# A change to a kernel

A Trainium2 kernel in Tile for eight cores. Each change is traced through the code before it is run; then its result is given, and at the end why.

## The reference

~~~python
import numpy as np
import jax
import jax.numpy as jnp
def _softmax(x, axis=-1):
    return jax.nn.softmax(x, axis=axis)
def _gelu(x):
    return jax.nn.gelu(x, approximate=True)
def _silu(x):
    return jax.nn.silu(x)
def _sigmoid(x):
    return jax.nn.sigmoid(x)
def _layernorm(x, axis=-1, eps=1e-05):
    m = jnp.mean(x, axis=axis, keepdims=True)
    v = jnp.var(x, axis=axis, keepdims=True)
    return (x - m) / jnp.sqrt(v + eps)
def _scatter_add(tgt, idx, src, axis=0):
    return tgt.at[idx].add(src)
def _segment_sum(src, seg, n):
    return jax.ops.segment_sum(src, seg, n)
kernel_name = 'mk_adj_preln_d1_adj_r2_a31870'
def setup_float32(seed: int=0):
    np.random.seed(seed)
    _w = jnp.asarray
    def _rec_inputs():
        import jax
        import jax.numpy as jnp
        _gk = jax.random.key(0)
        x = -0.001547 + 1.001 * jax.random.normal(jax.random.fold_in(_gk, 1), (1354, 64), jnp.float32)
        _w = (1.0 + jnp.arange(1354, dtype=jnp.float32)) ** (-0.5)
        _w = _w / _w.mean()
        _pij = jnp.clip(0.0118168 * _w[:, None] * _w[None, :], 0.0, 1.0)
        _a = jax.random.uniform(jax.random.fold_in(_gk, 2), (1354, 1354)) < _pij
        _a = jnp.logical_or(_a, jnp.eye(1354, dtype=bool))
        _af = _a.astype(jnp.float32)
        _af = _af * jax.random.uniform(jax.random.fold_in(_gk, 3), (1354, 1354), jnp.float32, 0.05, 1)
        adj = _af
        return (x, adj)
    x, adj = _rec_inputs()
    def _L0_gnn_setup():
        import jax, jax.numpy as jnp
        import numpy as np
        def _laplacian(A):
            d = jnp.sum(A, axis=-1)
            dinv = 1.0 / jnp.sqrt(d)
            return A * dinv[:, None] * dinv[None, :]
        def _poly(A, theta):
            t = jax.nn.sigmoid(theta)
            N = A.shape[-1]
            P = jnp.eye(N, dtype=A.dtype)
            seg = P
            for i in range(theta.shape[0]):
                seg = seg @ A
                P = P + seg * t[i]
            return P
        key = jax.random.key(0)
        k1, k2, k3, k4 = jax.random.split(key, 4)
        N, DIN, DOUT, K_CHEB = (2048, 64, 64, 2)
        return {'x': jax.random.normal(k1, (N, DIN), dtype=jnp.float32), 'A': jax.random.uniform(k2, (N, N), dtype=jnp.float32), 'theta': jax.random.normal(k3, (K_CHEB,), dtype=jnp.float32), 'W': jax.random.normal(k4, (DOUT, DIN), dtype=jnp.float32) / np.float32(np.sqrt(DIN)), 'b': jnp.zeros((DOUT,), dtype=jnp.float32), 'k': 4}
    _L0_gnn_all = _L0_gnn_setup()
    _L0_gnn_in = {k: v for k, v in _L0_gnn_all.items() if k in ('theta', 'W', 'b')}
    del _L0_gnn_all
    return {'x': x, 'adj': adj, 'L0_gnn_theta': _L0_gnn_in['theta'], 'L0_gnn_W': _L0_gnn_in['W'], 'L0_gnn_b': _L0_gnn_in['b']}
def reference_float32(x, adj, L0_gnn_theta, L0_gnn_W, L0_gnn_b):
    import jax
    import jax.numpy as jnp
    def _L0_gnn_ref(x, A, theta, W, b, k):
        import jax, jax.numpy as jnp
        import numpy as np
        def _laplacian(A):
            d = jnp.sum(A, axis=-1)
            dinv = 1.0 / jnp.sqrt(d)
            return A * dinv[:, None] * dinv[None, :]
        def _poly(A, theta):
            t = jax.nn.sigmoid(theta)
            N = A.shape[-1]
            P = jnp.eye(N, dtype=A.dtype)
            seg = P
            for i in range(theta.shape[0]):
                seg = seg @ A
                P = P + seg * t[i]
            return P
        S = _laplacian(A)
        S = _poly(S, theta)
        S = _laplacian(S)
        rank = jnp.argsort(jnp.argsort(-S, axis=-1), axis=-1)
        mask = jnp.where(rank < k, jnp.float32(1.0), jnp.float32(0.0))
        S = S * mask
        x = S @ x
        return x @ W.T + b
    h = jnp.maximum(_layernorm(x, axis=-1), 0.0)
    x = x + _L0_gnn_ref(h, adj, L0_gnn_theta, L0_gnn_W, L0_gnn_b, 4)
    return x
_drawn_inputs = setup_float32
def setup_float32(seed=0):
    import zlib
    import numpy as np
    out = dict(_drawn_inputs(seed))
    spreads = {'L0_gnn_b': (0.0, 0.1)}
    factors = {'L0_gnn_theta': 64.0}
    for name, (base, spread) in spreads.items():
        noise = np.random.default_rng([zlib.crc32(name.encode()), seed]).standard_normal(out[name].shape)
        drawn = base * np.exp(spread * noise) if base else spread * noise
        out[name] = jnp.asarray(drawn.astype(out[name].dtype))
    for name, factor in factors.items():
        out[name] = (out[name] * factor).astype(out[name].dtype)
    return out
def setup_inputs():
    return {k: jnp.asarray(v).astype(jnp.bfloat16) for k, v in setup_float32(0).items()}
def reference(**inputs):
    out = reference_float32(**{k: v.astype(jnp.float32) for k, v in inputs.items()})
    return jax.tree.map(lambda v: v.astype(jnp.bfloat16), out)
~~~

## The kernel

This version passes the check below.

~~~python
import numpy as np
import ml_dtypes
import concourse.bass as bass
from concourse import mybir
F32 = mybir.dt.float32
BF = mybir.dt.bfloat16
AL = mybir.AluOpType
AF = mybir.ActivationFunctionType
AX = mybir.AxisListType
N = 1354
NT = 11
B2 = 1018
KP = [128] * 8 + [112] * 3
BC = [512, 512, 330]
ZO = [0, 512, 768, 1024, 1226]
ZW = [512, 256, 256, 202, 128]
NEG = -(1.0 - 2.0 ** -22)
SWD = [256, 256, 224]
def input_shard_spec():
    return {}
def kernel(tc, ins, outs):
    nc = tc.nc
    x, A, theta, W, b = (ins[k] for k in ("x", "adj", "L0_gnn_theta", "L0_gnn_W", "L0_gnn_b"))
    out = outs[0]
    bf = ml_dtypes.bfloat16
    e2 = np.zeros((42, 98 + 336), np.float32)
    for i in range(42):
        e2[i, 98 + 112 * (i // 14) + i % 14] = 1.0
    e2_tab = nc.inline_tensor(e2.astype(bf), name="e2_tab")
    with tc.sbuf_pool(name="sb", bufs=1) as sb, tc.psum_pool(name="ps", bufs=1) as ps, tc.manual_schedule():
        def T(shape, dt, name):
            return sb.tile(shape, dt, name=name)
        def bank(name, tag, dt=F32):
            return ps.tile([128, 512 if dt == F32 else 1024], dt, name=name, tag=tag)
        Ac1 = T([128, N], BF, "Ac1")
        T2f = T([128, N], BF, "T2f")
        At = [T([128, NT, BC[i]], BF, f"At{i}") for i in range(3)]
        IB = T([128, 128], BF, "IB")
        E2 = T([106, 224], BF, "E2")
        SW = T([106, 106], F32, "SW")
        th = T([128, 2], BF, "th")
        t = T([128, 2], F32, "t")
        bb = T([128, 64], BF, "bb")
        Wn = T([64, 64], BF, "Wn")
        xo = T([128, 2, 64], BF, "xo")
        zl = T([128, 128], BF, "zl")
        on = T([128, 128], BF, "on")
        zr = T([128, 512], BF, "zr")
        KD = T([128, NT], F32, "KD")
        V2 = T([128, NT], BF, "V2")
        Q2 = T([128, 3, 2], BF, "Q2")
        QA = T([128, 8, 2], BF, "QA")
        qb2 = T([106, 736], F32, "qb2")
        g = T([128, NT, 64], BF, "g")
        YG1 = T([128, 8, 64], BF, "YG1")
        YG2 = T([112, 3, 64], BF, "YG2")
        own_d = T([128, 2], F32, "own_d")
        d1h = T([128, 3], F32, "d1h")
        eps = T([128, 1], F32, "eps")
        d2s = T([106, 1], F32, "d2s")
        dum = T([128, 1], F32, "dum")
        ee = T([128, 2], F32, "ee")
        nth = T([128, 2], F32, "nth")
        jnk = T([128, N], BF, "jnk")
        jnk2 = T([42, N], BF, "jnk2")
        qb = T([128, N], F32, "qb")
        Z1 = T([128, N + 32], F32, "Z1")
        Z2 = T([106, 736], F32, "Z2")
        def own1(src, c0, c1, i):
            return src[0:1024, c0:c1].rearrange("(p c) d -> p c d", c=8)[:, bass.ds(i, 1), :].rearrange(
                "p c d -> p (c d)")
        def own2(src, c0, c1, i):
            v = src[B2:N, c0:c1].rearrange("(t c p) d -> t c p d", t=3, c=8)
            return v[:, bass.ds(i, 1), :, :].rearrange("t c p d -> t (c p) d")
        def ktile(ap, s):
            if s < 8:
                return ap[:, 0:1024].rearrange("p (a c) -> p c a", c=8)[:, s, :]
            return ap[:, B2 + 112 * (s - 8):B2 + 112 * (s - 7)]
        hist = []
        def dma(depth, out_, in_, eng=None):
            i = (eng or nc.sync).dma_start(out=out_, in_=in_)
            if depth and len(hist) >= depth:
                tc.add_manual_dep(i.ins, hist[-depth].ins.name, mybir.DependencyInfo(
                    mybir.DependencyClass.Sync, mybir.DependencyReason.DATA), reason="pace loads")
            hist.append(i)
        def after(op):
            tc.add_manual_dep(hist[-1].ins, op.ins.name, mybir.DependencyInfo(
                mybir.DependencyClass.Sync, mybir.DependencyReason.DATA), reason="pace loads")
        def load(depth, s0, s1, i, eng=None):
            p = KP[s0]
            c0, c1 = 512 * i, 512 * i + BC[i]
            if s0 < 8:
                src = A[0:1024, c0:c1].rearrange("(a c) d -> a c d", c=8)[:, s0:s1, :]
            else:
                r = B2 + 112 * (s0 - 8)
                src = A[r:r + 112 * (s1 - s0), c0:c1].rearrange("(s a) d -> a s d", a=112)
            dma(depth, At[i][0:p, s0:s1, :], src, eng)
        nc.vector.memset(IB[:], 0.0)
        nc.vector.memset(zr[:], 0.0)
        nc.vector.memset(dum[:], 1.0)
        nc.vector.memset(ee[:], float(np.e))
        nc.vector.memset(KD[:, 8:NT], 1.0)
        nc.vector.memset(eps[:], 1e-5)
        nc.vector.memset(d2s[:], 0.0)
        nc.vector.memset(own_d[:], 1.0)
        nc.gpsimd.memset(zl[:], 0.0)
        nc.gpsimd.dma_start(out=th[:], in_=theta[:].unsqueeze(0).broadcast_to([128, 2]))
        nc.gpsimd.affine_select(out=IB[:], in_=IB[:], compare_op=AL.not_equal, fill=1.0, base=0,
                                pattern=[[-1, 128]], channel_multiplier=1)
        nc.vector.memset(Z2[:], 0.0)
        nc.vector.memset(qb2[:], 0.0)
        nc.vector.memset(SW[:], 0.0)
        nc.vector.memset(E2[:], 0.0)
        pidv = nc.vector.partition_id()
        for arm in tc.SwitchCoreId([mybir.EngineType.SP, mybir.EngineType.Pool], n=512):
            me = arm.logical % 8
            nc.gpsimd.dma_start(out=xo[:, 0, :], in_=own1(x, 0, 64, me))
            nc.gpsimd.dma_start(out=xo[0:42, 1, :], in_=own2(x, 0, 64, me))
            nc.sync.dma_start(out=Ac1[:, 0:1024], in_=own1(A, 0, 1024, me))
            nc.sync.dma_start(out=T2f[0:42, :], in_=own2(A, 0, N, me))
            nc.sync.dma_start(out=Ac1[:, 1024:N], in_=own1(A, 1024, N, me))
            for s in range(4):
                load(0, s, s + 1, 0)
            nc.sync.dma_start(out=T2f[64:106, 0:N - 4], in_=own2(A, 4, N, me))
            hist.clear()
        with tc.collective(replica_groups=[list(range(8))], sems=7,
                           shared_outs=[KD[:], V2[:], Q2[:], QA[:], g[:], YG1[:], YG2[:]]) as cc:
            sem = cc.sems
            def gather(i, o1, o2, K1, K2, K):
                i1 = cc.remote_dma_broadcast_einops(K1, o1, remote_sem=sem[i], repeat="R p f -> S p R f")
                i2 = cc.remote_dma_broadcast_einops(K2, o2, remote_sem=sem[i],
                                                    repeat="R (t p) f -> S (R p) t f", sizes={"p": 14})
                cc.wait_inc(sem[i], i1 + i2, acquire=[K[:]])
            nc.gpsimd.tensor_scalar(out=nth[:], in0=th[:], scalar1=-1.0, scalar2=88.0, op0=AL.mult, op1=AL.min)
            nc.gpsimd.tensor_tensor(out=nth[:], in0=ee[:], in1=nth[:], op=AL.pow)
            U1 = [bank(f"U1_{i}", f"u1_{i}") for i in range(2)] + [None, bank("U1_2", "u1_2")]
            U2 = [bank(f"U2_{i}", f"u2_{i}") for i in range(3)]
            for u, w in ((U1[0], 512), (U2[0], 256), (U1[1], 512), (U2[1], 256), (U2[2], 256), (U1[3], 512)):
                nc.tensor.matmul(u[:, 0:w], zl[:], zr[:, 0:w], start=True, stop=True, skip_group_check=True)
            def warm(n, w=512, i=3):
                for _ in range(n):
                    nc.tensor.matmul(U1[i][:, 0:w], zl[:], zr[:, 0:w], start=True, stop=True, skip_group_check=True)
            warm(1, 256)
            nc.scalar.activation(dum[:], dum[:], AF.Abs_reciprocal_sqrt)
            AT = T([128, NT, 170], BF, "AT")
            pA = bank("pA0", "A", BF)
            pB = bank("pB0", "B", BF)
            def rowsum(j, src, acc):
                return nc.vector.tensor_scalar(out=j, in0=src, scalar1=1.0, scalar2=0.0, op0=AL.mult, op1=AL.add,
                                        accum_out=acc)
            stt = T([128, 2, 6], F32, "stt")
            mv = T([128, 2, 2], F32, "mv")
            rs = T([128, 2], F32, "rs")
            hh = T([128, 2, 64], BF, "hh")
            hT = T([128, 256], BF, "hT")
            WT = T([128, 64], BF, "WT")
            go = T([128, 2, 64], BF, "go")
            xb = T([128, 2, 64], F32, "xb")
            PO = [128, 42]
            rdo = T([128, 2], F32, "rdo")
            sd = T([128, 2], F32, "sd")
            al = T([128, 2], F32, "al")
            ga = T([128, 2], F32, "ga")
            nc.scalar.activation(jnk[:, 0:448], Ac1[:, 0:448], AF.Identity, accum_out=d1h[:, 2:3])
            rowsum(jnk[:, 448:1024], Ac1[:, 448:1024], d1h[:, 0:1])
            r2 = nc.scalar.activation(jnk[:, 1024:N], Ac1[:, 1024:N], AF.Identity, accum_out=d1h[:, 1:2])
            rowsum(jnk2[:], T2f[0:42, :], own_d[0:42, 1:2])
            nc.vector.scalar_tensor_tensor(out=own_d[:, 0:1], in0=d1h[:, 0:1], scalar=d1h[:, 2:3], in1=d1h[:, 1:2],
                                           op0=AL.add, op1=AL.add)
            gather(0, own_d[:, 0:1], own_d[0:42, 1:2], KD[:, 0:8].unsqueeze(2), KD[0:112, 8:NT].unsqueeze(2), KD)
            for s in range(8):
                nc.tensor.transpose(pA[:, s * 128:(s + 1) * 128], ktile(Ac1[:], s), IB[:])
            pC = bank("pC0", "u1_2", BF)
            for s in range(8, NT):
                tc_ = nc.tensor.transpose(pC[0:112, (s - 8) * 128:(s - 7) * 128], ktile(Ac1[:], s), IB[:])
                gate = tc_ if s == 8 else gate
            for s in range(NT):
                nc.tensor.transpose(pB[0:KP[s], s * 42:(s + 1) * 42], ktile(T2f[0:42, :], s), IB[0:42, 0:42])
            load(0, 4, 5, 0)
            after(gate)
            for s in range(5, NT):
                load(6, s, s + 1, 0)
            for s0, s1 in ((0, 1), (1, 2), (2, 3), (3, 4), (4, 5), (5, 6), (6, 7), (7, 8), (8, 10), (10, 11)):
                load(6, s0, s1, 1)
            for s0, s1 in ((0, 2), (2, 4), (4, 6), (6, 8), (8, 10), (10, 11)):
                load(5, s0, s1, 2)
            def feat(r):
                p = PO[r]
                nc.vector.bn_stats(out=stt[0:p, r, :], in_=xo[0:p, r, :])
                nc.vector.bn_aggr(out=mv[0:p, r, :], in_=stt[0:p, r, :])
                nc.vector.tensor_scalar(out=hh[0:p, r, :], in0=xo[0:p, r, :], scalar1=mv[0:p, r, 0:1], scalar2=0.0,
                                        op0=AL.subtract, op1=AL.max)
            def pre1(i):
                nc.scalar.activation(U1[i][:, 0:ZW[i]], Ac1[:, ZO[i]:ZO[i] + ZW[i]], AF.Identity, scale=t[:, 0:1])
            def pre2(i):
                if i < 2:
                    for lo in (0, 64):
                        nc.scalar.activation(
                            U2[i][lo:lo + 42, 0:256].rearrange("p (a c) -> p a c", c=4),
                            T2f[lo:lo + 42, 512 * i:512 * i + 512].rearrange("p (a c) -> p a c", c=8)[:, :, 0:4],
                            AF.Identity, scale=t[lo:lo + 42, 0:1])
                else:
                    nc.scalar.activation(U2[i][0:42, 0:224], T2f[0:42, B2:1242], AF.Identity, scale=t[0:42, 0:1])
                    nc.scalar.activation(U2[i][64:106, 2:224], T2f[64:106, 1128:1350], AF.Identity,
                                         scale=t[64:106, 0:1])
            nc.scalar.copy(AT[:, 0:4, 42:170], pA[:, 0:512].rearrange("p (s c) -> p s c", c=128))
            nc.scalar.copy(AT[:, 4:8, 42:170], pA[:, 512:1024].rearrange("p (s c) -> p s c", c=128))
            nc.vector.tensor_scalar_add(nth[:], nth[:], 1.0)
            nc.vector.tensor_copy(AT[0:112, 8:NT, 42:170], pC[0:112, 0:384].rearrange("p (s c) -> p s c", c=128))
            nc.vector.reciprocal(t[:], nth[:])
            nc.vector.memset(AT[0:6, 8, 42:170], 0.0)
            nc.vector.tensor_copy(AT[:, 0:8, 0:42], pB[:, 0:336].rearrange("p (s c) -> p s c", c=42))
            rd = T([128, NT], F32, "rd")
            V1 = T([128, NT], BF, "V1")
            rdt = T([128, NT], F32, "rdt")
            nc.scalar.activation(V1[:], KD[:], AF.Abs_reciprocal_sqrt)
            nc.vector.tensor_copy(AT[0:112, 8:NT, 0:42], pB[0:112, 336:462].rearrange("p (s c) -> p s c", c=42))
            nc.vector.reciprocal(rd[:], KD[:])
            nc.vector.memset(AT[0:6, 8, 0:42], 0.0)
            nc.gpsimd.tensor_scalar_mul(rdt[:], rd[:], t[:, 1:2])
            def diag(i):
                lo, hi = ((0, 64), (64, 96), (96, 128))[i]
                v = U1[i][:, 0:ZW[i]].rearrange("p (a c) -> p a c", c=8)[lo:hi, :, bass.ds(pidv, 1)].rearrange(
                    "p a c -> p (a c)")
                nc.vector.scalar_tensor_tensor(out=v, in0=IB[lo:hi, lo:hi], scalar=own_d[lo:hi, 0:1], in1=v,
                                               op0=AL.mult, op1=AL.add)
            warm(2, i=1)
            def matvec(V, nm, tag):
                s_ = bank(nm, tag)
                for c, o in ((0, 42), (1, 0)):
                    for s in (0, 1, 2, 3, 4, 5, 6, 7, 9, 10, 8):
                        p = KP[s]
                        nc.tensor.matmul(s_[:, c:c + 1], AT[0:p, s, o:o + 128], V[0:p, s:s + 1],
                                         start=(s == 0), stop=(s == 8))
                return s_
            L = T([128, NT, 170], BF, "L")
            def lscale(s, eng, two=False):
                p = KP[s]
                if two:
                    eng.tensor_scalar(out=L[0:p, s, :], in0=AT[0:p, s, :], scalar1=rd[0:p, s:s + 1],
                                      scalar2=t[0:p, 1:2], op0=AL.mult, op1=AL.mult)
                elif eng is nc.scalar:
                    nc.scalar.activation(L[0:p, s, :], AT[0:p, s, :], AF.Identity, scale=rdt[0:p, s:s + 1])
                else:
                    eng.tensor_scalar_mul(L[0:p, s, :], AT[0:p, s, :], rdt[0:p, s:s + 1])
            def main1(i, ks):
                for s in ks:
                    nc.tensor.matmul(U1[i][:, 0:ZW[i]], L[0:KP[s], s, 42:170],
                                     At[ZO[i] // 512][0:KP[s], s, ZO[i] % 512:ZO[i] % 512 + ZW[i]],
                                     start=False, stop=(s == NT - 1), skip_group_check=True)
            def main2(i, ks):
                for s in ks:
                    p = KP[s]
                    kw = dict(start=False, stop=(s == NT - 1), skip_group_check=True)
                    if i < 2:
                        v = At[i][0:p, s, :].rearrange("p (a c) -> p a c", c=8)
                        nc.tensor.matmul(U2[i][0:42, 0:256], L[0:p, s, 0:42], v[:, :, 0:4], **kw)
                        nc.tensor.matmul(U2[i][64:106, 0:256], L[0:p, s, 0:42], v[:, :, 4:8], **kw)
                    else:
                        nc.tensor.matmul(U2[i][0:42, 6:168], L[0:p, s, 0:42], At[2][0:p, s, 0:162], **kw)
                        nc.tensor.matmul(U2[i][64:106, 56:224], L[0:p, s, 0:42], At[2][0:p, s, 162:330], **kw)
            pre1(0)
            lscale(0, nc.vector, True)
            lscale(1, nc.vector, True)
            nc.vector.reciprocal(rdo[:], own_d[:])
            mv1 = matvec(V1, "mv1", "A")
            lscale(2, nc.vector)
            Vo = T([128, 2], BF, "Vo")
            be = T([128, 2], F32, "be")
            nc.vector.tensor_mul(Vo[:], mv1[:, 0:2], rdo[:])
            gather(1, Vo[:, 0:1], Vo[0:42, 1:2], V2[:, 0:8].unsqueeze(2), V2[0:112, 8:NT].unsqueeze(2), V2)
            for s, e in ((3, 1), (4, 0), (5, 0), (6, 1)):
                lscale(s, nc.scalar if e else nc.vector)
            main1(0, range(0, 7))
            nc.gpsimd.dma_start(out=Wn[:], in_=W[:, :])
            nc.gpsimd.dma_start(out=d2s[64:106, :], in_=own_d[0:42, 1:2])
            for s, e in ((7, 0), (8, 0), (9, 1), (10, 0)):
                lscale(s, nc.scalar if e else nc.vector)
            nc.scalar.activation(sd[:], own_d[:], AF.Abs_reciprocal_sqrt)
            nc.vector.tensor_mul(sd[:], sd[:], own_d[:])
            nc.vector.tensor_scalar_mul(ga[:], sd[:], t[:, 0:1])
            nc.vector.tensor_scalar_mul(al[:], sd[:], t[:, 1:2])
            nc.vector.tensor_mul(be[:], mv1[:, 0:2], ga[:])
            nc.vector.tensor_add(be[:], be[:], own_d[:])
            pre1(1)
            pre2(0)
            diag(1)
            nc.vector.tensor_copy(d2s[0:42, :], own_d[0:42, 1:2])
            mv2 = matvec(V2, "mv2", "B")
            qo = T([128, 2], F32, "qo")
            Qo = T([128, 2, 2], BF, "Qo")
            for r in range(2):
                nc.scalar.activation(qo[:, r:r + 1], mv2[:, r:r + 1], AF.Abs_reciprocal_sqrt, scale=al[:, r:r + 1],
                                     bias=be[:, r:r + 1])
                with nc.allow_low_precision("high part of a two-part value"):
                    nc.vector.tensor_copy(Qo[:, r, 0:1], qo[:, r:r + 1])
                nc.vector.tensor_sub(Qo[:, r, 1:2], qo[:, r:r + 1], Qo[:, r, 0:1])
            inc = cc.remote_dma_broadcast_einops(QA[:], Qo[:, 0, :], remote_sem=sem[2], repeat="R p f -> S p R f")
            cc.wait_inc(sem[2], inc, acquire=[QA[:]])
            inc = cc.remote_dma_broadcast_einops(Q2[0:112, :, :], Qo[0:42, 1, :], remote_sem=sem[6],
                                                 repeat="R (t p) f -> S (R p) t f", sizes={"p": 14})
            cc.wait_inc(sem[6], inc, acquire=[Q2[:]])
            pidg = nc.gpsimd.partition_id()
            for o, a, c in ((0, 0, 0), (64, 168, 56)):
                nc.gpsimd.dma_start(out=E2[o:o + 42, c:c + 168], in_=e2_tab[:, bass.ds(98 + a - pidg * 14, 168)])
            pre2(1)
            main1(0, range(7, NT))
            pre2(2)
            nc.vector.memset(hT[:], 0.0)
            nc.vector.memset(WT[:], 0.0)
            feat(0)
            feat(1)
            for r in range(2):
                nc.scalar.activation(rs[0:PO[r], r:r + 1], mv[0:PO[r], r, 1:2], AF.Abs_reciprocal_sqrt, bias=eps[0:PO[r], :])
            nc.vector.memset(on[:], 1.0)
            diag(0)
            def qcopy(i, pq):
                nc.scalar.copy(qb[:, 512 * i:512 * i + BC[i]], pq[:, 0:BC[i]])
                c0 = 256 * i
                if i < 2:
                    v = qb[:, 512 * i:512 * i + 512].rearrange("p (a c) -> p a c", c=8)
                    for lo, c in ((0, 0), (64, 4)):
                        nc.gpsimd.tensor_copy(qb2[lo:lo + 42, c0:c0 + 256].rearrange("p (a c) -> p a c", c=4),
                                              v[lo:lo + 42, :, c:c + 4])
                else:
                    nc.gpsimd.tensor_copy(qb2[0:42, c0 + 6:c0 + 168], qb[0:42, 1024:1186])
                    nc.gpsimd.tensor_copy(qb2[64:106, c0 + 56:c0 + 224], qb[64:106, 1186:N])
            def expand01():
                pq = [bank("pq0", "A"), bank("pq1", "B")]
                for s in range(8):
                    for h in range(2):
                        for i in range(2):
                            r = slice(64 * i, 64 * i + 64)
                            nc.tensor.matmul(pq[i][:].rearrange("p (a c) -> p c a", c=8)[:, s, :],
                                             QA[r, s, h:h + 1].broadcast_to([64, 128]), IB[r, r],
                                             start=(h == 0), stop=(h == 1))
                return pq
            def expand2(tag):
                pq = bank("pq2", tag)
                for s in range(8, NT):
                    a = 6 if s == 8 else 0
                    c = B2 + 112 * (s - 8) + a - 1024
                    for h in range(2):
                        nc.tensor.matmul(pq[:, c:c + 112 - a], Q2[0:112, s - 8, h:h + 1].broadcast_to([112, 128]),
                                         IB[0:112, a:112], start=(h == 0), stop=(h == 1))
                return pq
            c2 = T([106, 48], F32, "c2")
            m2 = c2[:, 0:24].rearrange("p (a b) -> p a b", b=8)
            f1 = T([128, 8], F32, "f1")
            f2 = T([106, 8], F32, "f2")
            def zmul1(i):
                c0, c1 = ZO[i], ZO[i] + ZW[i]
                nc.vector.tensor_mul(Z1[:, c0:c1], U1[i][:, 0:ZW[i]], qb[:, c0:c1])
            def zmax1(i):
                nc.vector.max(out=Z1[:, N + 8 * i:N + 8 * i + 8], in_=Z1[:, ZO[i]:ZO[i] + ZW[i]])
            def zmul2(i):
                c0, w = 256 * i, SWD[i]
                nc.vector.tensor_mul(Z2[:, c0:c0 + w], U2[i][0:106, 0:w], qb2[:, c0:c0 + w])
            def zmax2(i):
                nc.vector.max(out=m2[:, i, :], in_=Z2[:, 256 * i:256 * i + SWD[i]])
            M1 = T([128, N], BF, "M1")
            M2 = T([106, 736], BF, "M2")
            MT1 = T([128, NT, 128], BF, "MT1")
            MT2 = T([128, 6, 106], BF, "MT2")
            R2 = T([106, 736], BF, "R2")
            D2 = T([106, 106], BF, "D2")
            R1 = T([128, 336], BF, "R1")
            S1 = T([128, 336], BF, "S1")
            D1 = T([128, 128], BF, "D1")
            nf1 = T([128, 1], F32, "nf1")
            nf2 = T([106, 1], F32, "nf2")
            def mask(Mt, Zt, f, c0, c1):
                nc.vector.scalar_tensor_tensor(out=Mt[:, c0:c1], in0=Zt[:, c0:c1], scalar=f[:, 3:4],
                                               in1=Zt[:, c0:c1], op0=AL.is_ge, op1=AL.mult)
            main2(0, range(0, NT))
            pf = bank("pf", "u1_2", BF)
            nc.tensor.transpose(pf[0:64, 0:128], hh[:, 0, :], IB[:])
            nc.tensor.transpose(pf[0:64, 128:170], hh[0:42, 1, :], IB[0:42, 0:42])
            nc.tensor.transpose(pf[0:64, 192:256], Wn[:], IB[0:64, 0:64])
            nc.scalar.copy(hT[0:64, 0:170], pf[0:64, 0:170])
            nc.scalar.copy(WT[0:64, :], pf[0:64, 192:256])
            pq = expand01()
            pq2 = expand2("u1_2")
            pg = pq2[:, 330:458]
            nc.tensor.matmul(pg[:, 0:64], hT[:, 0:128], WT[:], start=True, stop=True)
            nc.tensor.matmul(pg[:, 64:128], hT[:, 128:256], WT[:], start=True, stop=True)
            qcopy(0, pq[0])
            qcopy(1, pq[1])
            zmul1(0)
            zmul2(0)
            zmax1(0)
            zmax2(0)
            nc.vector.scalar_tensor_tensor(out=U2[2][0:106, 0:224], in0=E2[:], scalar=d2s[:], in1=U2[2][0:106, 0:224],
                                           op0=AL.mult, op1=AL.add)
            main1(1, range(NT))
            U1[3] = bank("U1_2b", "u1_0")
            main2(1, range(0, NT))
            nc.scalar.activation(go[:, 0, :], pg[:, 0:64], AF.Identity, scale=rs[:, 0:1])
            nc.scalar.activation(go[0:42, 1, :], pg[0:42, 64:128], AF.Identity, scale=rs[0:42, 1:2])
            qcopy(2, pq2)
            nc.gpsimd.tensor_copy(SW[0:42, 64:106], IB[0:42, 0:42])
            nc.gpsimd.tensor_copy(SW[64:106, 0:42], IB[64:106, 64:106])
            nc.gpsimd.dma_start(out=bb[:], in_=b[:].unsqueeze(0).broadcast_to([128, 64]))
            U1[2] = bank("U1_1b", "u2_0")
            pre1(2)
            diag(2)
            zmul1(1)
            zmul2(1)
            zmax2(1)
            U1.append(bank("U1_3", "u2_1"))
            pre1(3)
            pre1(4)
            nc.gpsimd.tensor_tensor(out=xb[:, 0, :], in0=xo[:, 0, :], in1=bb[:], op=AL.add)
            nc.gpsimd.tensor_tensor(out=xb[0:42, 1, :], in0=xo[0:42, 1, :], in1=bb[0:42], op=AL.add)
            gather(3, go[:, 0, :], go[0:42, 1, :], g[:, 0:8, :], g[0:112, 8:NT, :], g)
            nc.gpsimd.memset(g[0:6, 8, :], 0.0)
            main2(2, range(NT))
            zmul2(2)
            zmax2(2)
            zmax1(1)
            main1(2, range(0, 9))
            s_ = bank("sw", "B")
            nc.tensor.matmul(s_[0:106, 0:24], SW[:], c2[:, 0:24], start=True, stop=True)
            main1(2, range(9, NT))
            nc.vector.tensor_copy(c2[:, 24:48], s_[0:106, 0:24])
            nc.vector.max(out=f2[:], in_=c2[:])
            zmul1(2)
            nc.gpsimd.tensor_scalar_mul(nf2[:], f2[:, 3:4], NEG)
            nc.gpsimd.tensor_scalar(out=M2[:, 512:736], in0=Z2[:, 512:736], scalar1=f2[:, 3:4], scalar2=f2[:, 3:4],
                                    op0=AL.is_ge, op1=AL.mult)
            nc.gpsimd.tensor_scalar(out=D2[:], in0=IB[0:106, 0:106], scalar1=f2[:, 3:4], scalar2=0.5, op0=AL.mult,
                                    op1=AL.mult)
            nc.scalar.activation(R2[:], Z2[:], AF.Relu, bias=nf2[:])
            nc.scalar.activation(M2[:, 0:512], Z2[:, 0:512], AF.Sign, bias=nf2[:])
            zmax1(2)
            def rs_trans(pm, ks, D, n, ones, parts=(0, 1)):
                q = len(ks)
                o = pm[:, 0:q * 128].rearrange("p (s c) -> p s c", c=128)[:, :, 0:n]
                if ones and 0 in parts:
                    nc.tensor.matmul(o, on[0:n, :], D[:].unsqueeze(1).broadcast_to([n, q, n]), start=True, stop=False,
                                     skip_group_check=True)
                for h in parts:
                    for j, (a, b, p) in enumerate(ks):
                        nc.tensor.matmul(o[0:p, j, :], (a, b)[h], (IB, D)[h][0:n, 0:n],
                                         start=(not ones and h == 0 and j == 0), stop=(h == 1), skip_group_check=True)
            pms = []
            def mtrans2():
                for lo, hi, tag in ((4, 6, "u2_2"), (0, 2, "A"), (2, 4, "u1_2")):
                    pm = bank(f"pm2_{lo}", tag)
                    ks = []
                    for k in range(lo, hi):
                        if k < 4:
                            v = [X[:, 0:512].rearrange("p (a c) -> p c a", c=4)[:, k, :] for X in (R2, M2)]
                        else:
                            v = [X[:, 512 + 112 * (k - 4):624 + 112 * (k - 4)] for X in (R2, M2)]
                        ks.append((v[0], v[1], 128 if k < 4 else 112))
                    rs_trans(pm, ks, D2 if lo < 4 else IB, 106, lo < 4)
                    pms.append(pm)
            def mevac2(h):
                lo, hi, p = ((4, 6, 112), (0, 2, 128), (2, 4, 128))[h]
                nc.scalar.copy(MT2[0:p, lo:hi, :],
                               pms[h][0:p, 0:(hi - lo) * 128].rearrange("p (s c) -> p s c", c=128)[:, :, 0:106])
            main1(3, range(0, NT))
            main1(4, range(0, NT))
            zmul1(3)
            zmax1(3)
            mtrans2()
            mevac2(0)
            zmul1(4)
            nc.vector.max(out=f1[:], in_=Z1[:, ZO[4]:N + 32])
            def mask1(k0, k1):
                if k0 == 8:
                    nc.vector.scalar_tensor_tensor(out=M1[:, 1024:N], in0=Z1[:, 1024:N], scalar=f1[:, 3:4],
                                                   in1=Z1[:, 1024:N], op0=AL.is_ge, op1=AL.mult)
                    return
                z = Z1[:, 0:1024].rearrange("p (a c) -> p a c", c=8)[:, :, k0:k1]
                m = M1[:, 0:1024].rearrange("p (a c) -> p a c", c=8)[:, :, k0:k1]
                nc.vector.scalar_tensor_tensor(out=m, in0=z, scalar=f1[:, 3:4], in1=z, op0=AL.is_ge, op1=AL.mult)
            y1 = bank("y1", "B")
            y2 = bank("y2", "u1_1")
            prods = [(4, 0, 8), (4, 64, 9), (5, 0, 9), (5, 64, 10)]
            prods += [(k, o, k + (4 if o else 0)) for k in range(4) for o in (0, 64)]
            yo1 = T([128, 64], BF, "yo1")
            yo2 = T([42, 64], BF, "yo2")
            yt2 = T([42, 64], F32, "yt2")
            first1 = [True]
            def ymm1(ss, last=False):
                for s in ss:
                    nc.tensor.matmul(y1[:, 0:64], MT1[0:KP[s], s, :], g[0:KP[s], s, :], start=first1[0],
                                     stop=(last and s == ss[-1]))
                    first1[0] = False
            def trans1(tag, ss):
                pm = bank(f"pm1_{ss[0]}", tag, BF)
                for k, s in enumerate(ss):
                    nc.tensor.transpose(pm[0:KP[s], k * 128:(k + 1) * 128], ktile(M1[:], s), IB[:])
                return pm
            def evac1(pm, ss, eng):
                p = KP[ss[0]]
                d, v = MT1[0:p, ss[0]:ss[-1] + 1, :], pm[0:p, 0:len(ss) * 128].rearrange("p (s c) -> p s c", c=128)
                if eng is nc.scalar:
                    nc.scalar.copy(d, v)
                else:
                    nc.vector.tensor_copy(d, v)
            nc.gpsimd.tensor_scalar(out=S1[:], in0=Z1[:, B2:N], scalar1=f1[:, 3:4], scalar2=None, op0=AL.is_ge)
            mask1(0, 3)
            mask1(3, 6)
            mask1(6, 8)
            mevac2(1)
            nc.scalar.activation(nf1[:], f1[:, 3:4], AF.Identity, scale=-1.0)
            mevac2(2)
            nc.scalar.activation(R1[:], Z1[:, B2:N], AF.Relu, bias=nf1[:])
            nc.scalar.activation(D1[:], IB[:], AF.Identity, scale=f1[:, 3:4])
            for k, (c, o, s) in enumerate(prods):
                nc.tensor.matmul(y2[0:42, 0:64], MT2[0:KP[s], c, o:o + 42], g[0:KP[s], s, :], start=(k == 0),
                                 stop=(k == len(prods) - 1))
            pmA = trans1("u2_0", (0, 1, 2))
            evac1(pmA, (0, 1, 2), nc.scalar)
            nc.scalar.activation(yt2[:], y2[0:42, 0:64], AF.Identity, scale=qo[0:42, 1:2])
            pm = bank("pm1_8", "u1_0")
            kc = [(R1[:, 112 * k:112 * k + 112], S1[:, 112 * k:112 * k + 112], 112) for k in range(3)]
            rs_trans(pm, kc, D1, 128, False, (0,))
            pmB = trans1("u2_1", (3, 4, 5))
            evac1(pmB, (3, 4, 5), nc.vector)
            rs_trans(pm, kc, D1, 128, False, (1,))
            nc.scalar.copy(MT1[0:112, 8:NT, :], pm[0:112, 0:384].rearrange("p (s c) -> p s c", c=128))
            pmC = trans1("A", (6, 7))
            evac1(pmC, (6, 7), nc.vector)
            nc.gpsimd.tensor_tensor(out=yo2[:], in0=yt2[:], in1=xb[0:42, 1, :], op=AL.add)
            i2 = cc.remote_dma_broadcast_einops(YG2[:], yo2[:], remote_sem=sem[4],
                                                repeat="R (t p) f -> S (R p) t f", sizes={"p": 14})
            ymm1((0, 1, 2))
            ymm1((3, 4, 5))
            ymm1((8, 9, 10))
            ymm1((6, 7), True)
            nc.vector.scalar_tensor_tensor(out=yo1[:], in0=y1[:, 0:64], scalar=qo[:, 0:1], in1=xb[:, 0, :],
                                           op0=AL.mult, op1=AL.add)
            i1 = cc.remote_dma_broadcast_einops(YG1[:], yo1[:], remote_sem=sem[5], repeat="R p f -> S p R f")
            cc.wait_inc(sem[4], i2, acquire=[YG2[:]])
            cc.wait_inc(sem[5], i1, acquire=[YG1[:]])
        nc.scalar.dma_start(out=out[1130:N, :].rearrange("(t p) d -> p t d", p=112), in_=YG2[:, 1:3, :])
        nc.scalar.dma_start(out=out[1024:1130, :], in_=YG2[6:112, 0, :])
        nc.sync.dma_start(out=out[0:1024, :].rearrange("(p c) d -> p c d", c=8), in_=YG1[:])
~~~

## The check

Each version is built for the chip and then run in the instruction-level simulator with its race detector on. The run must end, and the outputs must be finite and agree with the reference within bounds. A version can fail by a data race, a semaphore race, a deadlock, NaN or inf, wrong values, a read of memory that it has not written, or a refusal by the build. The simulator fills memory that was never written with NaN and refuses most reads of bytes that still belong to an earlier tile. Tile gives a tile its slot at its first write; tiles of one tag take their slots in the order in which the code first writes them, while other ready work may be reordered; a deadlock over slots is found when the kernel is built. The race detector takes semaphore waits and drains, with what follows from them, as order. Queue order serves between TensorE's matmuls and transposes, except in the row-tile case below; on another engine it does not order a compute instruction's write after an earlier compute instruction's read, whatever the distance. It also counts as data races, when nothing orders them, two engines on one PSUM bank and 32-partition quadrant, reads included; two matmuls from different row tiles of one tiling mode into one bank and quadrant; and two Pool instructions in which different Q7 cores both read or both write the same 16 partitions, the cores being counted from each operand's start partition. A wait on an engine's compute instruction covers its earlier compute instructions. Most reads of SBUF or PSUM bytes last written under another tensor's name are refused, padding included.

## Change 1, to the kernel above

~~~diff
--- before.py
+++ after.py
@@ -33,7 +33,7 @@
         def bank(name, tag, dt=F32):
             return ps.tile([128, 512 if dt == F32 else 1024], dt, name=name, tag=tag)
         Ac1 = T([128, N], BF, "Ac1")
-        T2f = T([128, N], BF, "T2f")
+        T2f = T([128, N + 16], BF, "T2f")
         At = [T([128, NT, BC[i]], BF, f"At{i}") for i in range(3)]
         IB = T([128, 128], BF, "IB")
         E2 = T([106, 224], BF, "E2")
@@ -107,6 +107,7 @@
         nc.gpsimd.dma_start(out=th[:], in_=theta[:].unsqueeze(0).broadcast_to([128, 2]))
         nc.gpsimd.affine_select(out=IB[:], in_=IB[:], compare_op=AL.not_equal, fill=1.0, base=0,
                                 pattern=[[-1, 128]], channel_multiplier=1)
+        nc.vector.memset(T2f[0:42, N:N + 16], 0.0)
         nc.vector.memset(Z2[:], 0.0)
         nc.vector.memset(qb2[:], 0.0)
         nc.vector.memset(SW[:], 0.0)
@@ -117,7 +118,7 @@
             nc.gpsimd.dma_start(out=xo[:, 0, :], in_=own1(x, 0, 64, me))
             nc.gpsimd.dma_start(out=xo[0:42, 1, :], in_=own2(x, 0, 64, me))
             nc.sync.dma_start(out=Ac1[:, 0:1024], in_=own1(A, 0, 1024, me))
-            nc.sync.dma_start(out=T2f[0:42, :], in_=own2(A, 0, N, me))
+            nc.sync.dma_start(out=T2f[0:42, 0:N], in_=own2(A, 0, N, me))
             nc.sync.dma_start(out=Ac1[:, 1024:N], in_=own1(A, 1024, N, me))
             for s in range(4):
                 load(0, s, s + 1, 0)
@@ -164,7 +165,7 @@
             nc.scalar.activation(jnk[:, 0:448], Ac1[:, 0:448], AF.Identity, accum_out=d1h[:, 2:3])
             rowsum(jnk[:, 448:1024], Ac1[:, 448:1024], d1h[:, 0:1])
             r2 = nc.scalar.activation(jnk[:, 1024:N], Ac1[:, 1024:N], AF.Identity, accum_out=d1h[:, 1:2])
-            rowsum(jnk2[:], T2f[0:42, :], own_d[0:42, 1:2])
+            rowsum(jnk2[:], T2f[0:42, 0:N], own_d[0:42, 1:2])
             nc.vector.scalar_tensor_tensor(out=own_d[:, 0:1], in0=d1h[:, 0:1], scalar=d1h[:, 2:3], in1=d1h[:, 1:2],
                                            op0=AL.add, op1=AL.add)
             gather(0, own_d[:, 0:1], own_d[0:42, 1:2], KD[:, 0:8].unsqueeze(2), KD[0:112, 8:NT].unsqueeze(2), KD)
@@ -175,7 +176,9 @@
                 tc_ = nc.tensor.transpose(pC[0:112, (s - 8) * 128:(s - 7) * 128], ktile(Ac1[:], s), IB[:])
                 gate = tc_ if s == 8 else gate
             for s in range(NT):
-                nc.tensor.transpose(pB[0:KP[s], s * 42:(s + 1) * 42], ktile(T2f[0:42, :], s), IB[0:42, 0:42])
+                c = B2 + 112 * (s - 8)
+                nc.tensor.transpose(pB[:, s * 42:(s + 1) * 42],
+                                    ktile(T2f[0:42, :], s) if s < 8 else T2f[0:42, c:c + 128], IB[0:42, 0:42])
             load(0, 4, 5, 0)
             after(gate)
             for s in range(5, NT):
@@ -209,13 +212,12 @@
             nc.vector.tensor_copy(AT[0:112, 8:NT, 42:170], pC[0:112, 0:384].rearrange("p (s c) -> p s c", c=128))
             nc.vector.reciprocal(t[:], nth[:])
             nc.vector.memset(AT[0:6, 8, 42:170], 0.0)
-            nc.vector.tensor_copy(AT[:, 0:8, 0:42], pB[:, 0:336].rearrange("p (s c) -> p s c", c=42))
             rd = T([128, NT], F32, "rd")
             V1 = T([128, NT], BF, "V1")
             rdt = T([128, NT], F32, "rdt")
             nc.scalar.activation(V1[:], KD[:], AF.Abs_reciprocal_sqrt)
-            nc.vector.tensor_copy(AT[0:112, 8:NT, 0:42], pB[0:112, 336:462].rearrange("p (s c) -> p s c", c=42))
             nc.vector.reciprocal(rd[:], KD[:])
+            nc.vector.tensor_copy(AT[:, :, 0:42], pB[:, 0:462].rearrange("p (s c) -> p s c", c=42))
             nc.vector.memset(AT[0:6, 8, 0:42], 0.0)
             nc.gpsimd.tensor_scalar_mul(rdt[:], rd[:], t[:, 1:2])
             def diag(i):
@@ -224,7 +226,8 @@
                     "p a c -> p (a c)")
                 nc.vector.scalar_tensor_tensor(out=v, in0=IB[lo:hi, lo:hi], scalar=own_d[lo:hi, 0:1], in1=v,
                                                op0=AL.mult, op1=AL.add)
-            warm(2, i=1)
+            warm(1, i=1)
+            warm(1, 128, i=1)
             def matvec(V, nm, tag):
                 s_ = bank(nm, tag)
                 for c, o in ((0, 42), (1, 0)):
~~~

### Trace

1. The diff, in order.
 - `T2f` grows from 1354 to 1370 columns, 32 bytes more per partition.
 - A new VectorE memset writes `T2f[0:42, N:N + 16]`.
 - The load of `T2f[0:42]` and its `rowsum` now name `0:N`.
 - The `pB` transposes for s = 8..10 take 128-column windows and write 128 partitions.
 - Two evacuations of `pB` become one copy of 462 columns into `AT[:, :, 0:42]`, placed after `reciprocal(rd)`.
 - `warm(2, i=1)` becomes `warm(1, i=1)` and `warm(1, 128, i=1)`, both on `U1[1]`, tag `u1_1`.

2. Do the three windows stay inside written columns? c = 1018 + 112·(s − 8) gives 1018..1145 at s = 8, 1130..1257 at s = 9 and 1242..1369 at s = 10. The last ends at the tile width of 1370. Columns 0..1353 come from `T2f[0:42, 0:N]` and 1354..1369 from the memset, under the same name. The DMA and the memset name disjoint bytes, and the second DMA goes to partitions 64..105. No byte is unwritten, and the growth is too small for a space sum.

3. Are the other users of `T2f` undisturbed? `rowsum(jnk2[:], T2f[0:42, 0:N], ...)` keeps source and destination both at 1354 columns, so the pad is not summed. `pre2` addresses explicit ranges ending at 1350. `ktile` for s < 8 slices 0:1024. All agree in shape.

4. Are the transposes legal? Input [42, 128] with identity [42, 42] gives output [128, 42]. `pB` is a 1024-column bf16 bank of 2 KiB; s = 10 ends at column 462. Each output starts at byte 84·s, a multiple of 4, with 42 elements, an even count. The Trainium skill, on PSUM, states that a PE transpose of 2-byte elements writes pairs as 4-byte words; here every pair is an aligned word, so each element lands at its address.

5. Does the merged copy read anything unwritten or spoil `AT`? All eleven transposes now write 128 partitions, so `pB[:, 0:462]` is whole. The destination is columns 0..41 of each slab; `pA` and `pC` evacuations fill 42..169. Rows 112..127 of slabs 8..10 get values belonging to the next slab or zeros, but `matvec`, `lscale` and `main2` read `0:p` with p = 112 there. `nc.vector.memset(AT[0:6, 8, 0:42], 0.0)` is still written after the copy, so the six overlapping rows are zeroed last. Tile orders the VectorE write-after-write by the overlapping tile access.

6. Can the later position of the copy close a cycle? It follows `reciprocal(rd[:], KD[:])`, which needs gather 0. Gather 0 sends `own_d`, computed earlier on VectorE and ScalarE from `Ac1` and `T2f`. Nothing gather 0 waits for depends on `pB`. The next user of tag `B` is `mv2`, which is written long after. No wait leads back.

7. What do the two warm matmuls leave in the bank of `U1[1]`? `warm` issues `nc.tensor.matmul(U1[i][:, 0:w], zl[:], zr[:, 0:w], start=True, ...)`. The first has w = 512: zeros and set bits on columns 0..511, all four quadrants. The second has w = 128 and again `start=True`. The Trainium skill, on PSUM, states that such a first matmul clears the written bits of the whole 2 KiB bank on the quadrants written, whichever bytes it writes, then sets bits only for its own columns. After it, columns 0..127 have bits set; columns 128..511 hold zero data with bits clear.

8. Is any of 128..511 used later under accumulation? `ZW[1]` is 256, so `U1[1]` carries columns 0..255. `pre1(1)` writes `U1[1][:, 0:256]` on ScalarE with t0·A for global columns 512..767, and `diag(1)` adds `own_d` times the identity on partitions 64..95 by VectorE. The PSUM page states that writes by these two engines neither set nor clear the bits. Then `main1(1, range(NT))` runs with `start=False`.

9. Trips of `main1(1)`. At s = 0, columns 0..127 have bits set, so the product adds onto the seed. Columns 128..255 have bits clear: the matmul overwrites the seed and sets the bits. At s = 5 and s = 10 both halves accumulate. The final columns 128..255 hold t1·A·A terms alone, for global columns 640..767, on all 128 partitions.

10. Does some matmul between the warm and `main1(1)` restore the bits? The matmuls written in between go to `mv1` (A), `mv2` (B), `U1[0]`, the `U2` banks, `pf`, `pq0`, `pq1` and `pq2`. None has tag `u1_1`; the next taker of that tag is `y2`, after `U1[1]` is done. The other narrow start, `warm(1, 256)`, goes to `U1[3]` on `u1_2`, which is retired for `pC0`. So the loss stands.

11. Is the loss large? In `diag(1)`, the view has 32 groups of 8 columns; partition 64 + a takes column 8a + pid. For a = 16..31 the column is 128 or more, so partitions 80..95 lose their diagonal `own_d` term on each of eight cores: 128 rows of the output. That term is the identity of the polynomial, generally the leading entry of its row, and it normally sits among the top four. `zmul1(1)` and `zmax1(1)` then rank without it, and the row sum `g` product lacks it. Other rows also lose t0·A entries in those 128 columns if t0 is not saturated to zero. All values stay finite, since the data there are zeros or real products, and the normalisers come from `mv2`, which is untouched.

12. Weighing. The `T2f` and `pB` changes close on the new memset, the full 128-partition transposes and the `0:p` reads. The narrow `start=True` on `U1[1]` fails on every schedule, since TensorE writes land in issue order and nothing re-sets the bits. No race, hang or refusal was found ahead of it. The forecast is finite outputs with 128 rows clearly off.

Verdict before the run: it gives wrong values (chance of passing: 3 in 100).

### Result

The version gave wrong values.

~~~text
AssertionError: relative error 8.330578e-02 > 2e-2
assert 0.0833057824224479 < 0.02
~~~

## Trying a fix

Step 7 found it, with steps 9 and 10. The relative error 8.330578e-02 over 2e-2 fits `warm(1, 128, i=1)` leaving columns 128..255 of `U1[1]` with clear bits. The last start there must cover `ZW[1]` = 256; swapping the two warms supplies it.

~~~diff
--- before.py
+++ after.py
@@ -227,6 +227,6 @@
                 nc.vector.scalar_tensor_tensor(out=v, in0=IB[lo:hi, lo:hi], scalar=own_d[lo:hi, 0:1], in1=v,
                                                op0=AL.mult, op1=AL.add)
+            warm(1, 128, i=1)
             warm(1, i=1)
-            warm(1, 128, i=1)
             def matvec(V, nm, tag):
                 s_ = bank(nm, tag)
~~~

The 512-column start now comes last, so all columns have set bits and zero data before `pre1(1)` and `diag(1)` write their seeds, and `main1(1)` adds to both halves. Both warms, the padded `T2f`, the full windows and the merged copy stay. The swap adds no tile, byte, semaphore or engine crossing. A smaller error hidden in the merged copy is the remaining risk, and steps 2 to 5 speak against it. Chance of passing: 96 in 100.

The patched version passed the check.

The run confirms that with the full-width start last the outputs meet the bound; the patched version was not run on a chip. The patch cures the fault: the bits of columns 128..255 are set before the seeds arrive. It gives up no part of the change and adds no wait. A second warm of width 256, in the order of the change, would also cover `ZW[1]`. The `T2f` and `pB` hunks passed with the swap, but no run tested any of them alone.

## Why change 1 failed

The PSUM page of the Trainium skill gives the deciding rule: a `start=True` matmul clears the written bits of the whole 2 KiB bank on its quadrants and sets them for its own columns alone. Before the change, `warm(2, i=1)` was protected by its full width, which set every column's bit again. The page gives the rule as measured on trn2, so a chip would also compute wrong values (not run).

The trace in hindsight. Step 7 decided it, by following the bits rather than the data after the narrow start; steps 8 and 9 carried that to the overwritten seed. Step 10 has a false detail: "the `U2` banks". Between the warms and `main1(1)` the only matmuls that write one of them are those of `main2(0, range(0, NT))`, into `U2[0]`; `main2(1, ...)` and `main2(2, ...)` are written later. The conclusion stands, as none has tag `u1_1`. The same step's "The other narrow start" is also false: the zeroing loop issues 256-wide `start=True` matmuls on `U2[0]`, `U2[1]` and `U2[2]`, which cover every column used there. Step 11's "normally sits among the top four" is a guess about the data that the code does not prove; its count of 128 rows holds. The patched version differs from the failing one by the order of the two warms alone, so its pass puts the wrong values on that order and bears out steps 2 to 6, which found no fault in the `T2f` and `pB` part.

To carry over. When the width or order of a `start=True` matmul that prepares a PSUM bank changes, check that the last such matmul covers every column that ScalarE or VectorE later seeds for `start=False` accumulation, or that a later matmul sets the remaining bits before the seed is written. Zeros left in the data do not show that the written bits are set.
